# A change to a kernel

A Trainium2 kernel in Tile for eight cores. Each change is traced through the code before it is run; then its result is given, and at the end why.

## The inputs

From the reference program:

~~~python
kernel_name = 'mk_recurrent_d2_jaxref_r8_695a0a'
~~~

The reference program's inputs, by name, type and shape, before any split over the cores:

~~~text
L0_attn_x: bfloat16 [8, 512, 128]
L0_attn_Wq: bfloat16 [128, 128]
L0_attn_Wk: bfloat16 [128, 128]
L0_attn_Wv: bfloat16 [128, 128]
L0_attn_Wo: bfloat16 [128, 128]
L0_attn_bo: bfloat16 [128]
L0_attn_gamma: bfloat16 [128]
L0_attn_beta: bfloat16 [128]
L0_ffn_router_w: bfloat16 [8, 128]
L0_ffn_w1: bfloat16 [8, 512, 128]
L0_ffn_b1: bfloat16 [8, 512]
L0_ffn_w2: bfloat16 [8, 128, 512]
L0_ffn_b2: bfloat16 [8, 128]
L1_attn_Wqkv: bfloat16 [384, 128]
L1_attn_bqkv: bfloat16 [384]
L1_attn_Wd: bfloat16 [128, 128]
L1_attn_bd: bfloat16 [128]
L1_ffn_w_g: bfloat16 [128, 8]
L1_ffn_c_fc: bfloat16 [8, 128, 512]
L1_ffn_c_proj: bfloat16 [8, 512, 128]
~~~

## The kernel

This version passes the check below.

~~~python
import numpy as np
import concourse.bass as bass
import concourse.tile as tile
from concourse import mybir
from concourse.kernels.custom_comms.mesh import tile_mesh_allgather_device
f32 = mybir.dt.float32
f16 = mybir.dt.float16
b16 = mybir.dt.bfloat16
AF = mybir.ActivationFunctionType
ALU = mybir.AluOpType
AX = mybir.AxisListType
GROUPS = [list(range(8))]
CAP = 1280.0
BIG = -1.0e30
def input_shard_spec():
    return {"L0_attn_x": (("core_a", "core_b", "hbm"), None, None)}
def _consts(nc):
    import ml_dtypes
    p = np.arange(128)
    ident = np.eye(128, dtype=np.float32)
    mu = np.where(p[None, :] > p[:, None], BIG, 0.0).astype(np.float32)
    ms = np.where(p[None, :] <= p[:, None], BIG, 0.0).astype(np.float32)
    tri = (p[:, None] < p[None, :]).astype(np.float32)
    q = np.arange(32)
    mrep = np.tile(np.where(q[None, :] >= q[:, None], BIG, 0.0).astype(np.float32), (4, 16))
    irep = np.tile(np.eye(32, dtype=np.float32), (4, 16))
    ang = np.arange(512, dtype=np.float64).reshape(4, 128).T
    cs = np.stack([np.cos(ang), np.sin(ang)], 1).astype(np.float32).reshape(128, 8)
    rank = np.zeros((8, 128, 8), np.float32)
    for c in range(8):
        rank[c, :, :c] = 1.0
    b32 = np.concatenate([ident, cs], 1)
    bb = np.concatenate([ident, mu, ms, tri, mrep], 1).astype(ml_dtypes.bfloat16)
    bh = np.concatenate([ident, irep], 1).astype(np.float16)
    return (
        nc.inline_tensor(np.ascontiguousarray(b32), name="kc_b32"),
        nc.inline_tensor(np.ascontiguousarray(bb), name="kc_bb"),
        nc.inline_tensor(np.ascontiguousarray(bh), name="kc_bh"),
        nc.inline_tensor(rank, name="kc_rank"),
    )
def kernel(tc: tile.TileContext, ins: dict, outs: list) -> None:
    nc = tc.nc
    out = outs[0]
    pid = nc.sync.partition_id()
    b32_d, bb_d, bh_d, rank_d = _consts(nc)
    import contextlib
    with contextlib.ExitStack() as st:
        st.enter_context(nc.allow_low_precision(reason="fp16 and bf16 operands are chosen per stage"))
        cp = st.enter_context(tc.tile_pool(name="const", bufs=1))
        wp = st.enter_context(tc.tile_pool(name="work", bufs=2))
        ps = st.enter_context(tc.psum_pool(name="ps", bufs=2))
        def psum(tag, shape, dt=f32, bufs=2):
            return ps.tile(shape, dt, tag=tag, name=tag, bufs={"a": 2, "s2": 2, "c": 2}[tag])
        xb = cp.tile([128, 4, 128], b16, name="xb")
        nc.sync.dma_start(out=xb[:], in_=ins["L0_attn_x"][0].rearrange("(t p) d -> p t d", p=128))
        b32t = cp.tile([128, 136], f32, name="b32t")
        nc.scalar.dma_start(out=b32t[:], in_=b32_d[:, :])
        bbt = cp.tile([128, 1024], b16, name="bbt")
        nc.scalar.dma_start(out=bbt[:], in_=bb_d[:, :])
        bht = cp.tile([128, 640], f16, name="bht")
        id32 = b32t[:, 0:128]
        cosT = b32t[:, 128:132]
        sinT = b32t[:, 132:136]
        idb, mub, msb, trib = (bbt[:, 128 * i:128 * i + 128] for i in range(4))
        mrep = bbt[:, 512:1024]
        idh = bht[:, 0:128]
        irep = bht[:, 128:640]
        wA = cp.tile([128, 4, 128], b16, tag="wA", name="wA")
        for i, k in enumerate(("Wq", "Wv", "Wk", "Wo")):
            nc.sync.dma_start(out=wA[:, i], in_=ins["L0_attn_" + k][:, :])
        rw = cp.tile([8, 2, 128], b16, name="rw")
        nc.scalar.dma_start(out=rw[:, 0], in_=ins["L0_ffn_router_w"][:, :])
        nc.scalar.dma_start(out=rw[:, 1], in_=ins["L0_ffn_b2"][:, :])
        b1s = cp.tile([8, 512], b16, name="b1s")
        nc.scalar.dma_start(out=b1s[:], in_=ins["L0_ffn_b1"][:, :])
        w1s = cp.tile([128, 8, 4, 128], b16, tag="S1", name="w1s")
        w2s = cp.tile([128, 8, 512], b16, tag="G1", name="w2s")
        for e in range(0, 8, 2):
            nc.sync.dma_start(out=w1s[:, e:e + 2], in_=ins["L0_ffn_w1"][e:e + 2].rearrange("e (p c) d -> p e c d", c=4))
            nc.sync.dma_start(out=w2s[:, e:e + 2], in_=ins["L0_ffn_w2"][e:e + 2].rearrange("e d h -> d e h"))
        nc.sync.dma_start(out=bht[:], in_=bh_d[:, :])
        wqs = cp.tile([128, 4, 128], b16, name="wqs")
        nc.sync.dma_start(out=wqs[:, 0:3], in_=ins["L1_attn_Wqkv"].rearrange("(r p) d -> p r d", p=128))
        nc.sync.dma_start(out=wqs[:, 3], in_=ins["L1_attn_Wd"][:, :])
        cfc = cp.tile([128, 8, 512], b16, name="cfc")
        cpj = cp.tile([128, 8, 4, 128], b16, name="cpj")
        for e in range(0, 8, 4):
            nc.sync.dma_start(out=cfc[:, e:e + 4], in_=ins["L1_ffn_c_fc"][e:e + 4].rearrange("e d h -> d e h"))
            nc.sync.dma_start(out=cpj[:, e:e + 4], in_=ins["L1_ffn_c_proj"][e:e + 4].rearrange("e (p c) d -> p e c d", c=4))
        rmask = cp.tile([128, 8], f32, name="rmask")
        nc.sync.dma_start(out=rmask[:], in_=rank_d[bass.ds(pid, 1), :, :].rearrange("a p e -> (a p) e"))
        mhalf = cp.tile([128, 4], f32, name="mhalf")
        nc.gpsimd.memset(mhalf[:], -0.5)
        def layernorm(src, dst):
            stt = wp.tile([128, 4, 6], f32, tag="ln_st", name="ln_st")
            mv = wp.tile([128, 4, 2], f32, tag="ln_mv", name="ln_mv")
            rs = wp.tile([128, 4], f32, tag="ln_rs", name="ln_rs")
            rs2 = wp.tile([128, 4], f32, tag="ln_rs2", name="ln_rs2")
            for t in range(4):
                nc.vector.bn_stats(stt[:, t], src[:, t])
                nc.vector.bn_aggr(mv[:, t], stt[:, t])
            nc.vector.tensor_scalar(rs[:], mv[:, :, 1], 1e-5, None, op0=ALU.add)
            pw_ = nc.gpsimd.tensor_tensor(rs2[:], rs[:], mhalf[:], op=ALU.pow)
            for t in range(4):
                xl = nc.vector.tensor_scalar(dst[:, t], src[:, t], mv[:, t, 0:1], rs2[:, t:t + 1], op0=ALU.subtract, op1=ALU.mult)
            return pw_, xl
        def transpose4(src, n=4):
            p = psum("a", [128, 4, 128])
            for t in range(n):
                nc.tensor.transpose(p[:, t], src[:, t], id32)
            return p
        vec = cp.tile([128, 4, 128], b16, tag="vec", name="vec")
        for i, k in enumerate(("L0_attn_bo", "L0_attn_gamma", "L0_attn_beta", "L1_attn_bd")):
            nc.gpsimd.dma_start(out=vec[:, i], in_=ins[k][:].partition_broadcast(128))
        w32 = cp.tile([128, 4, 128], f32, tag="w32", name="w32")
        nc.scalar.copy(w32[:], wA[:])
        xn = cp.tile([128, 4, 128], f32, tag="xn", name="xn")
        pow0, xl0 = layernorm(xb, xn)
        with tc.issue_after(pow0.ins):
          bqkv = cp.tile([128, 384], b16, name="bqkv")
          nc.gpsimd.dma_start(out=bqkv[:], in_=ins["L1_attn_bqkv"][:].partition_broadcast(128))
          wg = cp.tile([128, 8], b16, name="wg")
          nc.gpsimd.dma_start(out=wg[:], in_=ins["L1_ffn_w_g"][:, :])
          oneb = cp.tile([128, 128], b16, name="oneb")
          nc.gpsimd.memset(oneb[:], 1.0)
          oneh = cp.tile([128, 2], f16, name="oneh")
          nc.gpsimd.memset(oneh[:], 1.0)
          rw32 = cp.tile([8, 2, 128], f32, tag="rw32", name="rw32")
          nc.gpsimd.tensor_copy(rw32[:], rw[:])
          vec32 = cp.tile([128, 4, 128], f32, name="vec32")
          nc.gpsimd.tensor_copy(vec32[:], vec[:])
          bqkv32 = cp.tile([128, 384], f32, name="bqkv32")
          nc.gpsimd.tensor_copy(bqkv32[:], bqkv[:])
          wg32 = cp.tile([128, 8], f32, name="wg32")
          nc.gpsimd.tensor_copy(wg32[:], wg[:])
          qaug = cp.tile([128, 4, 16, 32], f16, name="qaug")
          kaug = cp.tile([128, 4, 16, 32], f16, name="kaug")
          nc.gpsimd.memset(qaug[:], 0.0)
          nc.gpsimd.memset(kaug[:], 0.0)
          nc.gpsimd.memset(kaug[:, :, :, 8:9], 1.0)
          BD = [cp.tile([128, 16, 128], f16, name="BD%d" % g) for g in range(4)]
          for g in range(4):
              nc.gpsimd.memset(BD[g][:], 0.0)
        pT = transpose4(xn)
        xT32 = cp.tile([128, 512], f32, tag="xT32", name="xT32")
        xT16 = cp.tile([128, 512], f16, tag="xT16", name="xT16")
        nc.vector.tensor_copy(xT32[:], pT[:].rearrange("p t k -> p (t k)"))
        nc.scalar.copy(xT16[:], pT[:].rearrange("p t k -> p (t k)"))
        eq = cp.tile([128, 4, 128], f32, tag="eq", name="eq")
        vv = cp.tile([128, 4, 128], f32, tag="vv", name="vv")
        nmq = cp.tile([128, 4], f32, name="nmq")
        zq = cp.tile([128, 4], f32, name="zq")
        for tt in range(2):
            p = psum("a", [128, 2, 256])
            for u in range(2):
                t = 2 * tt + u
                nc.tensor.matmul(p[:, u], lhsT=xT32[:, 128 * t:128 * t + 128], rhs=w32[:, 0:2].rearrange("p a b -> p (a b)"), start=True, stop=True)
            nc.vector.tensor_reduce(nmq[:, 2 * tt:2 * tt + 2], p[:, :, 0:128], axis=AX.X, op=ALU.max, negate=True)
            for u in range(2):
                t = 2 * tt + u
                nc.scalar.activation(eq[:, t], p[:, u, 0:128], AF.Exp, bias=nmq[:, t:t + 1], accum_out=zq[:, t:t + 1])
            nc.vector.tensor_copy(vv[:, 2 * tt:2 * tt + 2], p[:, :, 128:256])
        pk = psum("a", [128, 512])
        nc.tensor.matmul(pk[:], lhsT=w32[:, 2], rhs=xT32[:], start=True, stop=True)
        nmk = cp.tile([128, 1], f32, name="nmk")
        zk = cp.tile([128, 1], f32, name="zk")
        nc.vector.tensor_reduce(nmk[:], pk[:], axis=AX.X, op=ALU.max, negate=True)
        ekT = cp.tile([128, 4, 128], f32, tag="ekT", name="ekT")
        exk = nc.scalar.activation(ekT[:].rearrange("p t k -> p (t k)"), pk[:], AF.Exp, bias=nmk[:], accum_out=zk[:])
        def router(xT, wr, nm):
            pr = psum("a", [128, 4, 8])
            for t in range(4):
                nc.tensor.matmul(pr[:, t], lhsT=xT[:, 128 * t:128 * t + 128], rhs=wr, start=True, stop=True)
            lg = cp.tile([128, 4, 8], f32, name=nm + "lg")
            nc.vector.tensor_copy(lg[:], pr[:])
            top = cp.tile([128, 4, 8], f32, name=nm + "top")
            for t in range(4):
                nc.vector.max(out=top[:, t], in_=lg[:, t])
            oh = cp.tile([128, 4, 16], f32, name=nm + "oh")
            sel = cp.tile([128, 4, 8], f32, name=nm + "sel")
            cw = cp.tile([128, 4, 8], f32, name=nm + "cw")
            z = cp.tile([128, 2, 4], f32, name=nm + "z")
            nc.vector.tensor_tensor(z[:, 0], top[:, :, 0], top[:, :, 1], op=ALU.subtract)
            nc.scalar.activation(z[:, 0], z[:, 0], AF.Tanh, scale=0.5)
            nc.vector.tensor_tensor(oh[:, :, 0:8], lg[:], top[:, :, 0:1].to_broadcast([128, 4, 8]), op=ALU.is_ge)
            nc.vector.tensor_tensor(sel[:], lg[:], top[:, :, 1:2].to_broadcast([128, 4, 8]), op=ALU.is_ge)
            nc.vector.tensor_tensor(oh[:, :, 8:16], sel[:], oh[:, :, 0:8], op=ALU.subtract)
            nc.vector.tensor_scalar(z[:, 1], z[:, 0], -0.5, 0.5, op0=ALU.mult, op1=ALU.add)
            nc.vector.tensor_scalar(z[:, 0], z[:, 0], 0.5, 0.5, op0=ALU.mult, op1=ALU.add)
            nc.vector.tensor_tensor(cw[:], oh[:, :, 0:8], z[:, 0].unsqueeze(2).to_broadcast([128, 4, 8]), op=ALU.mult)
            nc.vector.tensor_tensor(sel[:], oh[:, :, 8:16], z[:, 1].unsqueeze(2).to_broadcast([128, 4, 8]), op=ALU.mult)
            nc.vector.tensor_tensor(cw[:], cw[:], sel[:], op=ALU.add)
            return cw, oh
        p = psum("a", [128, 8])
        nc.tensor.transpose(p[:], rw32[:, 0], id32[0:8, 0:8])
        rwT = cp.tile([128, 8], f32, name="rwT")
        nc.vector.tensor_copy(rwT[:], p[:])
        cw_0, _ = router(xT32, rwT[:], "r0")
        with tc.issue_after(xl0.ins):
          w1T = cp.tile([128, 8, 4, 128], b16, tag="G2", name="w1T")
          w2T = cp.tile([128, 8, 4, 128], b16, tag="G3", name="w2T")
          b1T = cp.tile([128, 4, 8], f32, name="b1T")
          pb = psum("c", [128, 4, 8], b16)
          for c in range(4):
              nc.tensor.transpose(pb[:, c], b1s[:].rearrange("e (p c) -> e c p", c=4)[:, c], idb[0:8, 0:8])
          nc.vector.tensor_copy(b1T[:], pb[:])
          for e in range(8):
              pa = psum("c", [128, 4, 128], b16)
              for c in range(4):
                  nc.tensor.transpose(pa[:, c], w1s[:, e, c], idb)
              nc.vector.tensor_copy(w1T[:, e], pa[:])
              pa = psum("c", [128, 4, 128], b16)
              for c in range(4):
                  nc.tensor.transpose(pa[:, c], w2s[:, e].rearrange("d (p c) -> d c p", c=4)[:, c], idb)
              nc.scalar.copy(w2T[:, e], pa[:])
        p = transpose4(ekT)
        ek = cp.tile([128, 4, 128], f32, tag="ek", name="ek")
        nc.vector.tensor_copy(ek[:], p[:])
        p = transpose4(eq)
        eqT = cp.tile([128, 4, 128], f32, tag="eqT", name="eqT")
        nc.vector.tensor_copy(eqT[:], p[:])
        pc = psum("a", [128, 128])
        for t in range(4):
            nc.tensor.matmul(pc[:], lhsT=vv[:, t], rhs=ek[:, t], start=t == 0, stop=t == 3)
        ctT = cp.tile([128, 128], f32, name="ctT")
        nc.vector.tensor_copy(ctT[:], pc[:])
        rk = cp.tile([128, 1], f32, name="rk")
        nc.vector.reciprocal(rk[:], zk[:])
        rq = cp.tile([128, 4], f32, name="rq")
        nc.vector.reciprocal(rq[:], zq[:])
        pw = psum("a", [128, 128])
        nc.tensor.matmul(pw[:], lhsT=ctT[:], rhs=w32[:, 3], start=True, stop=True)
        cw0 = cp.tile([128, 128], f32, name="cw0")
        nc.vector.tensor_scalar(cw0[:], pw[:], rk[:], 128.0 ** -0.5, op0=ALU.mult, op1=ALU.mult)
        xnb = cp.tile([128, 4, 128], f32, tag="xnb", name="xnb")
        nc.gpsimd.tensor_tensor(xnb[:], xn[:], vec32[:, 0:1].to_broadcast([128, 4, 128]), op=ALU.add)
        po = psum("a", [128, 4, 128])
        s0 = cp.tile([128, 4, 128], f32, tag="s0", name="s0")
        for t in range(4):
            nc.tensor.matmul(po[:, t], lhsT=eqT[:, t], rhs=cw0[:], start=True, stop=True)
        for t in range(4):
            nc.vector.scalar_tensor_tensor(s0[:, t], po[:, t], rq[:, t:t + 1], xnb[:, t], op0=ALU.mult, op1=ALU.add)
        layernorm(s0, s0)
        nc.gpsimd.tensor_tensor(s0[:], s0[:], vec32[:, 1:2].to_broadcast([128, 4, 128]), op=ALU.mult)
        nc.gpsimd.tensor_tensor(s0[:], s0[:], vec32[:, 2:3].to_broadcast([128, 4, 128]), op=ALU.add)
        def moe(xT, lhs1, bias, lhs2, cw, acc):
            if bias is None:
                tmp8 = cp.tile([128, 8, 512], f16, tag="S1", name="tmp8")
            hq = {}
            for e in range(9):
                if e < 8:
                    hs = []
                    for c2 in range(2):
                        ph = [psum("c", [128, 512]) for u in range(2)] if bias is None else psum("s2", [128, 2, 512])
                        ph = [ph[u][:] if bias is None else ph[:, u] for u in range(2)]
                        for u in range(2):
                            nc.tensor.matmul(ph[u], lhsT=lhs1(e, 2 * c2 + u), rhs=xT[:], start=True, stop=True)
                        h = wp.tile([128, 2, 512], f16, tag="hh%d" % c2, name="hh%d" % c2)
                        for u in range(2):
                            if bias is not None:
                                last = nc.scalar.activation(h[:, u], ph[u], AF.Gelu, bias=bias[:, 2 * c2 + u, e:e + 1])
                            else:
                                last = nc.scalar.activation(h[:, u], ph[u], AF.Gelu)
                        hs += [h[:, 0], h[:, 1]]
                    hq[e] = hs
                if not e:
                    continue
                e -= 1
                hs = hq.pop(e)
                po = psum("a" if bias is None else "c", [128, 4, 128])
                for t in range(4):
                    for c in range(4):
                        nc.tensor.matmul(po[:, t], lhsT=hs[c][:, 128 * t:128 * t + 128], rhs=lhs2(e, c), start=c == 0, stop=c == 3)
                cwb = cw[:, :, e:e + 1].to_broadcast([128, 4, 128])
                if bias is not None:
                    for t in range(4):
                        nc.vector.scalar_tensor_tensor(acc[:, t], po[:, t], cw[:, t, e:e + 1], acc[:, t], op0=ALU.mult, op1=ALU.add)
                else:
                    tm = tmp8[:, e].rearrange("p (t d) -> p t d", t=4)
                    nc.scalar.copy(tm, po[:])
                    if e == 0:
                        nc.gpsimd.tensor_tensor(acc[:], tm, cwb, op=ALU.mult)
                    else:
                        tmp = wp.tile([128, 4, 128], f32, tag="mtmp", name="mtmp")
                        nc.gpsimd.tensor_tensor(tmp[:], tm, cwb, op=ALU.mult)
                        nc.gpsimd.tensor_tensor(acc[:], acc[:], tmp[:], op=ALU.add)
            return last
        acc0 = cp.tile([128, 4, 128], f32, tag="acc0", name="acc0")
        pcw = psum("a", [8, 4, 128])
        for t in range(4):
            nc.tensor.transpose(pcw[:, t], cw_0[:, t], id32)
        cwT = cp.tile([8, 4, 128], f32, tag="cwT", name="cwT")
        nc.vector.tensor_copy(cwT[:], pcw[:])
        pb2 = psum("a", [128, 4, 128])
        for t in range(4):
            nc.tensor.matmul(pb2[:, t], lhsT=cwT[:, t], rhs=rw32[:, 1], start=True, stop=True)
        nc.vector.tensor_copy(acc0[:], pb2[:])
        with tc.issue_after(exk.ins):
          moe(xT16, lambda e, c: w1T[:, e, c], b1T, lambda e, c: w2T[:, e, c], cw_0, acc0)
        u0 = cp.tile([128, 4, 128], f32, name="u0")
        th0 = cp.tile([128, 4, 128], f32, tag="g0th", name="th0")
        x1 = cp.tile([128, 4, 128], f32, name="x1")
        xn2 = cp.tile([128, 4, 128], f32, tag="xn", name="xn2")
        yT32 = cp.tile([128, 512], f32, tag="xT32", name="yT32")
        yT16 = cp.tile([128, 512], f16, tag="xT16", name="yT16")
        wqT = cp.tile([128, 3, 128], f16, name="wqT")
        wdT = cp.tile([128, 128], f16, name="wdT")
        pa = psum("c", [128, 4, 128], b16)
        for r in range(4):
            nc.tensor.transpose(pa[:, r], wqs[:, r], idb)
        nc.vector.tensor_copy(wqT[:], pa[:, 0:3])
        nc.vector.tensor_copy(wdT[:], pa[:, 3])
        qkv = cp.tile([128, 4, 384], f32, name="qkv")
        qk5 = qkv[:, :, 0:256].rearrange("p t (h d) -> p t h d", d=8)
        q4 = qkv[:, :, 0:128].rearrange("p t (h d) -> p t h d", d=8)
        k4 = qkv[:, :, 128:256].rearrange("p t (h d) -> p t h d", d=8)
        v4 = qkv[:, :, 256:384].rearrange("p t (h d) -> p t h d", d=8)
        stt = cp.tile([128, 4, 6], f32, name="st2")
        mv = cp.tile([128, 4, 2], f32, name="mv2")
        rs = cp.tile([128, 2, 4], f32, name="rs2")
        rt = cp.tile([128, 4, 4, 32], f32, name="rt")
        for hf in range(2):
            T = slice(2 * hf, 2 * hf + 2)
            nc.scalar.activation(th0[:, T], acc0[:, T], AF.Tanh, scale=0.5)
            nc.vector.tensor_tensor(u0[:, T], acc0[:, T], s0[:, T], op=ALU.mult)
            nc.vector.scalar_tensor_tensor(u0[:, T], th0[:, T], 1.0, u0[:, T], op0=ALU.add, op1=ALU.mult)
            nc.vector.scalar_tensor_tensor(x1[:, T], u0[:, T], 0.5, xb[:, T], op0=ALU.mult, op1=ALU.add)
            for t in range(2 * hf, 2 * hf + 2):
                nc.vector.bn_stats(stt[:, t], x1[:, t])
                nc.vector.bn_aggr(mv[:, t], stt[:, t])
            nc.vector.tensor_scalar(rs[:, 0, T], mv[:, T, 1], 1e-5, None, op0=ALU.add)
            nc.gpsimd.tensor_tensor(rs[:, 1, T], rs[:, 0, T], mhalf[:, T], op=ALU.pow)
        for hf in range(2):
            T = slice(2 * hf, 2 * hf + 2)
            C = slice(256 * hf, 256 * hf + 256)
            for t in range(2 * hf, 2 * hf + 2):
                nc.vector.tensor_scalar(xn2[:, t], x1[:, t], mv[:, t, 0:1], rs[:, 1, t:t + 1], op0=ALU.subtract, op1=ALU.mult)
            pT = psum("a", [128, 2, 128])
            for t in range(2):
                nc.tensor.transpose(pT[:, t], xn2[:, 2 * hf + t], id32)
            nc.scalar.copy(yT16[:, C], pT[:].rearrange("p t k -> p (t k)"))
            nc.vector.tensor_copy(yT32[:, C], pT[:].rearrange("p t k -> p (t k)"))
        for hf in range(2):
            T = slice(2 * hf, 2 * hf + 2)
            p = psum("s2", [128, 2, 512])
            for u in range(2):
                t = 2 * hf + u
                nc.tensor.matmul(p[:, u, 0:384], lhsT=yT16[:, 128 * t:128 * t + 128], rhs=wqT[:].rearrange("p a b -> p (a b)"), start=True, stop=True)
            nc.vector.tensor_tensor(qkv[:, T], p[:, :, 0:384], bqkv32[:].unsqueeze(1).to_broadcast([128, 2, 384]), op=ALU.add)
            ra, rb, rc, rd = (rt[:, i, T] for i in range(4))
            cb = cosT[:, T].unsqueeze(2).to_broadcast([128, 2, 32])
            sb = sinT[:, T].unsqueeze(2).to_broadcast([128, 2, 32])
            nc.gpsimd.tensor_tensor(ra, qk5[:, T, :, 0], cb, op=ALU.mult)
            nc.vector.tensor_tensor(rb, qk5[:, T, :, 1], sb, op=ALU.mult)
            nc.gpsimd.tensor_tensor(rc, qk5[:, T, :, 1], cb, op=ALU.mult)
            nc.vector.tensor_tensor(rd, qk5[:, T, :, 0], sb, op=ALU.mult)
            nc.vector.tensor_tensor(qk5[:, T, :, 0], ra, rb, op=ALU.subtract)
            nc.vector.tensor_tensor(qk5[:, T, :, 1], rc, rd, op=ALU.add)
            nc.vector.tensor_scalar(qaug[:, T, :, 0:8], q4[:, T], 8.0 ** -0.5, None, op0=ALU.mult)
            nc.gpsimd.tensor_copy(kaug[:, T, :, 0:8], k4[:, T])
        cw_1, oh = router(yT32, wg32[:], "r1")
        ohb = cp.tile([128, 4, 16], b16, name="ohb")
        nc.vector.tensor_copy(ohb[:], oh[:])
        pn = psum("a", [128, 5, 16])
        for t in range(4):
            for u in range(t):
                nc.tensor.matmul(pn[:, t], lhsT=oneb[:], rhs=ohb[:, u], start=u == 0, stop=False)
            nc.tensor.matmul(pn[:, t], lhsT=trib, rhs=ohb[:, t], start=t == 0, stop=True)
        for u in range(4):
            nc.tensor.matmul(pn[:, 4], lhsT=oneb[:], rhs=ohb[:, u], start=u == 0, stop=u == 3)
        rnk = cp.tile([128, 5, 16], f32, name="rnk")
        nc.vector.tensor_copy(rnk[:], pn[:])
        cnt = cp.tile([128, 8, 16], f32, name="cnt")
        mine = cp.tile([128, 16], f32, name="mine")
        nc.vector.tensor_copy(mine[:], rnk[:, 4])
        tile_mesh_allgather_device(tc, cnt[:], mine[:], "R p f -> S p R f", replica_groups=GROUPS)
        cm = cp.tile([128, 8, 16], f32, name="cm")
        nc.vector.tensor_tensor(cm[:], cnt[:], rmask[:].unsqueeze(2).to_broadcast([128, 8, 16]), op=ALU.mult)
        off = cp.tile([128, 16], f32, name="off")
        nc.vector.tensor_reduce(off[:], cm[:].rearrange("p r f -> p f r"), axis=AX.X, op=ALU.add)
        tot = cp.tile([128, 8], f32, name="tot")
        nc.vector.tensor_reduce(tot[:], cnt[:, :, 0:8].rearrange("p r f -> p f r"), axis=AX.X, op=ALU.add)
        nc.vector.tensor_tensor(off[:, 8:16], off[:, 8:16], tot[:], op=ALU.add)
        kp = cp.tile([128, 4, 16], f32, name="kp")
        nc.vector.tensor_tensor(kp[:], rnk[:, 0:4], off[:].unsqueeze(1).to_broadcast([128, 4, 16]), op=ALU.add)
        nc.vector.tensor_scalar(kp[:], kp[:], CAP, None, op0=ALU.is_lt)
        nc.vector.tensor_tensor(kp[:], kp[:], oh[:], op=ALU.mult)
        nc.vector.tensor_tensor(kp[:, :, 0:8], kp[:, :, 0:8], kp[:, :, 8:16], op=ALU.add)
        nc.vector.tensor_tensor(cw_1[:], cw_1[:], kp[:, :, 0:8], op=ALU.mult)
        qT = [cp.tile([128, 4, 128], f16, name="qT%d" % g) for g in range(4)]
        kT = [cp.tile([128, 4, 128], f16, name="kT%d" % g) for g in range(4)]
        def qk_transpose(src, dst, g, eng):
            p = psum("a", [128, 4, 128], f16)
            for t in range(4):
                nc.tensor.transpose(p[:, t], src[:, t, 4 * g:4 * g + 4].rearrange("p h d -> p (h d)"), idh)
            if eng is nc.scalar:
                nc.scalar.copy(dst[:], p[:])
            else:
                eng.tensor_copy(dst[:], p[:])
        for g in range(4):
            qk_transpose(qaug, qT[g], g, nc.vector)
            qk_transpose(kaug, kT[g], g, nc.scalar)
        acc1 = cp.tile([128, 4, 128], f32, name="acc1")
        cf4 = cfc[:].rearrange("d e (p c) -> d e c p", c=4)
        gelu_last = moe(yT16, lambda e, c: cf4[:, e, c], None, lambda e, c: cpj[:, e, c], cw_1, acc1)
        sg1 = cp.tile([128, 4, 128], f32, tag="acc0", name="sg1")
        nc.scalar.activation(sg1[:], acc1[:], AF.Tanh, scale=0.5)
        nc.gpsimd.tensor_scalar(sg1[:], sg1[:], 1.0, 0.5, op0=ALU.add, op1=ALU.mult)
        nc.gpsimd.tensor_tensor(sg1[:], sg1[:], acc1[:], op=ALU.mult)
        negm = cp.tile([128, 4, 16], f32, name="negm")
        def rowmax(g):
            for t in range(4):
                pp = [psum("s2", [128, 2, 512]) for _ in range(2)]
                for hh in range(4):
                    r = slice(32 * hh, 32 * hh + 8)
                    nc.tensor.matmul(pp[hh // 2][:, hh % 2, 0:128 * t + 128], lhsT=qT[g][r, t], rhs=kT[g][r, 0:t + 1].rearrange("p a b -> p (a b)"), start=True, stop=False, skip_group_check=True)
                for hh in range(4):
                    mm = nc.tensor.matmul(pp[hh // 2][:, hh % 2, 128 * t:128 * t + 128], lhsT=idb, rhs=mub, start=False, stop=True, skip_group_check=True)
                for hp in range(2):
                    h0 = 4 * g + 2 * hp
                    nc.vector.tensor_reduce(negm[:, t, h0:h0 + 2], pp[hp][:, :, 0:128 * t + 128], axis=AX.X, op=ALU.max, negate=True)
                yield mm
            nc.vector.tensor_copy(qaug[:, :, 4 * g:4 * g + 4, 8], negm[:, :, 4 * g:4 * g + 4])
            qk_transpose(qaug, qT[g], g, nc.vector)
            dgp = wp.tile([128, 4, 4, 9], f32, tag="dgp", name="dgp")
            nc.vector.tensor_tensor(dgp[:], qaug[:, :, 4 * g:4 * g + 4, 0:9], kaug[:, :, 4 * g:4 * g + 4, 0:9], op=ALU.mult)
            nc.vector.tensor_reduce(dg[:, :, 4 * g:4 * g + 4], dgp[:], axis=AX.X, op=ALU.add)
            yield mm
        dg = cp.tile([128, 4, 16], f32, name="dg")
        for g in range(3):
            for mm_last in rowmax(g):
                pass
        OFF = (0, 512, 896, 1152)
        ev = cp.tile([128, 4, 16, 8], f16, name="ev")
        ET = [cp.tile([128, 4, 1280], f16, tag="G%d" % g, name="ET%d" % g) for g in range(4)]
        A = [[cp.tile([128, 8, 8], f16, name="A%d_%d" % (c, I)) for I in range(4)] for c in range(2)]
        rz64 = [cp.tile([128, 4, 8], f32, name="rzs%d" % c) for c in range(2)]
        M64 = [cp.tile([128, 16, 64], f16, tag=("eq", "vv", "ekT", "ek")[g], name="M64_%d" % g) for g in range(4)]
        for g in range(4):
            for s_ in (1, 3):
                nc.gpsimd.memset(M64[g][32 * s_:32 * s_ + 32, :, 0:32], 0.0)
        QS = lambda s_: slice(32 * s_, 32 * s_ + 32)
        def exps(g):
            gs = slice(4 * g, 4 * g + 4)
            nc.scalar.activation(dg[:, :, gs], dg[:, :, gs], AF.Exp)
            for t in range(4):
                nc.gpsimd.tensor_tensor(ev[:, t, gs], v4[:, t, gs], dg[:, t, gs].unsqueeze(2).to_broadcast([128, 4, 8]), op=ALU.mult)
            for J in range(4):
                n = 512 - 128 * J
                if g == 0:
                    for hp in range(2):
                        pp = [psum("c", [128, 512]) for _ in range(2)]
                        for u in range(2):
                            hh = 2 * hp + u
                            r = slice(32 * hh, 32 * hh + 9)
                            nc.tensor.matmul(pp[u][:, 0:n], lhsT=kT[g][r, J], rhs=qT[g][r, J:4].rearrange("p a b -> p (a b)"), start=True, stop=False, skip_group_check=True)
                        for u in range(2):
                            nc.tensor.matmul(pp[u][:, 0:128], lhsT=idb, rhs=msb, start=False, stop=True, skip_group_check=True)
                        for u in range(2):
                            nc.scalar.activation(ET[g][:, 2 * hp + u, OFF[J]:OFF[J] + n], pp[u][:, 0:n], AF.Exp)
                    yield
                    continue
                pp = [psum("s2", [128, 2, 512]) for _ in range(2)]
                for hh in range(4):
                    r = slice(32 * hh, 32 * hh + 9)
                    nc.tensor.matmul(pp[hh // 2][:, hh % 2, 0:n], lhsT=kT[g][r, J], rhs=qT[g][r, J:4].rearrange("p a b -> p (a b)"), start=True, stop=False, skip_group_check=True)
                for hh in range(4):
                    nc.tensor.matmul(pp[hh // 2][:, hh % 2, 0:128], lhsT=idb, rhs=msb, start=False, stop=True, skip_group_check=True)
                for hp in range(2):
                    nc.scalar.activation(ET[g][:, 2 * hp:2 * hp + 2, OFF[J]:OFF[J] + n], pp[hp][:, :, 0:n], AF.Exp)
                yield
        QMo = cp.tile([128, 4, 2, 16, 32], f16, tag="S1", name="QMo")
        def inverse(g):
            pz = psum("a", [128, 4, 4])
            for I in range(4):
                for hh in range(4):
                    for J in range(I + 1):
                        o = OFF[J] + 128 * (I - J)
                        nc.tensor.matmul(pz[:, I, hh:hh + 1], lhsT=ET[g][:, hh, o:o + 128], rhs=oneh[:, 0:1], start=J == 0, stop=J == I)
            rz = cp.tile([128, 4, 4], f32, name="rz%d" % g)
            nc.vector.tensor_tensor(rz[:], pz[:], dg[:, :, 4 * g:4 * g + 4], op=ALU.add)
            nc.vector.reciprocal(rz[:], rz[:])
            nc.gpsimd.tensor_scalar(rz64[g // 2][:, :, 4 * (g % 2):4 * (g % 2) + 4], rz[:], 64.0, None, op0=ALU.mult)
            yield
            pe_ = psum("a", [128, 4, 4, 32])
            for J in range(4):
                for s_ in range(4):
                    o = OFF[J] + 32 * s_
                    nc.tensor.matmul(pe_[QS(s_), J], lhsT=idh[QS(s_), QS(s_)], rhs=ET[g][QS(s_), :, o:o + 32], start=True, stop=True, skip_group_check=True)
            QM = cp.tile([128, 2, 16, 32], f16, tag=("eqT", "xnb", "w32", "cwT")[g], name="QM")
            nc.vector.tensor_tensor(QM[:, 0], pe_[:].rearrange("p a b i -> p (a b) i"), rz[:].rearrange("p a b -> p (a b)").unsqueeze(2).to_broadcast([128, 16, 32]), op=ALU.mult)
            nc.vector.tensor_tensor(QMo[:, g, 1], QM[:, 0], irep.rearrange("p (a b) -> p a b", b=32), op=ALU.add)
            yield
            for k in range(5):
                Q = wp.tile([128, 16, 32], f16, tag="Q%d" % g, name="Q", bufs=1)
                nc.vector.transpose(Q[:].rearrange("p a b -> p (a b)"), QM[:, 0].rearrange("p a b -> p (a b)"))
                for s_ in range(4):
                    eng = nc.gpsimd if s_ == 3 else nc.vector
                    eng.tensor_copy(BD[g][QS(s_), :, QS(s_)], Q[QS(s_)])
                yield
                if k < 4:
                    QN = QMo[:, g] if k % 2 == 0 else cp.tile([128, 2, 16, 32], f16, tag=("eqT", "xnb", "w32", "cwT")[g], name="QM")
                if k == 4:
                    MT = wp.tile([128, 16, 32], f16, tag="MT%d" % g, name="MT", bufs=1)
                lo, hi = (0 if k < 4 else 1), (2 if k else 1)
                if g > 1:
                    pp = psum("s2", [128, 2, 8, 2, 32])
                for b in range(2):
                    fs = slice(8 * b, 8 * b + 8)
                    p = pp[:, b] if g > 1 else psum("ac"[b], [128, 8, 2, 32])
                    if k:
                        nc.tensor.matmul(p[:, :, 1], lhsT=idh, rhs=QM[:, 1, fs], start=True, stop=False, skip_group_check=True)
                    for f in range(8):
                        nc.tensor.matmul(p[:, f, lo:hi], lhsT=BD[g][:, 8 * b + f], rhs=QM[:, lo:hi, 8 * b + f], start=k == 0, stop=True, skip_group_check=True)
                    if k < 4:
                        nc.scalar.copy(QN[:, 0, fs], p[:, :, 0])
                    if k:
                        nc.scalar.copy(MT[:, fs] if k == 4 else QN[:, 1, fs], p[:, :, 1])
                QM = QN
                yield
            M = wp.tile([128, 16, 32], f16, tag="Q%d" % g, name="M", bufs=1)
            nc.vector.transpose(M[:].rearrange("p a b -> p (a b)"), MT[:].rearrange("p a b -> p (a b)"))
            nc.vector.tensor_tensor(M[:], M[:], rz[:].rearrange("p a b -> p (a b)").unsqueeze(2).to_broadcast([128, 16, 32]), op=ALU.mult)
            for s_ in range(4):
                c = 32 * (s_ % 2)
                (nc.gpsimd if s_ % 2 else nc.vector).tensor_copy(M64[g][QS(s_), :, c:c + 32], MT[QS(s_)])
            yield
            p = psum("a", [128, 16, 32])
            for s_ in (0, 2):
                for f in range(16):
                    nc.tensor.matmul(p[QS(s_ + 1), f], lhsT=ET[g][QS(s_), f % 4, OFF[f // 4] + 32 * s_ + 32:OFF[f // 4] + 32 * s_ + 64], rhs=M[QS(s_), f], start=True, stop=True, skip_group_check=True)
            U = wp.tile([128, 16, 32], f16, tag="U", name="U")
            nc.scalar.copy(U[QS(1)], p[QS(1)])
            nc.vector.tensor_copy(U[QS(3)], p[QS(3)])
            yield
            p = psum("a", [128, 16, 32])
            for s_ in (0, 2):
                for f in range(16):
                    nc.tensor.matmul(p[QS(s_), f], lhsT=U[QS(s_ + 1), f], rhs=MT[QS(s_ + 1), f], start=True, stop=True, skip_group_check=True)
            nc.scalar.copy(M64[g][QS(0), :, 32:64], p[QS(0)])
            nc.vector.tensor_copy(M64[g][QS(2), :, 32:64], p[QS(2)])
            yield
        def chain(c):
            pt = psum("c", [128, 4, 2, 8, 8])
            nc.vector.memset(pt[:], 0.0)
            for I in range(4):
                nc.tensor.matmul(pt[:, I, 0], lhsT=idh, rhs=ev[:, I, 8 * c:8 * c + 8], start=False, stop=False, skip_group_check=True)
                for J in range(I):
                    for h in range(8):
                        o = OFF[J] + 128 * (I - J)
                        nc.tensor.matmul(pt[:, I, 0, h], lhsT=ET[2 * c + h // 4][:, h % 4, o:o + 128], rhs=A[c][J][:, h], start=False, stop=J == I - 1, skip_group_check=True)
                Rt = wp.tile([128, 8, 8], f16, tag="R%d" % c, name="R")
                for s_ in range(2):
                    rr = slice(64 * s_, 64 * s_ + 64)
                    if s_:
                        for h in range(8):
                            nc.tensor.matmul(pt[rr, I, 0, h], lhsT=ET[2 * c + h // 4][0:64, h % 4, OFF[I] + 64:OFF[I] + 128], rhs=A[c][I][0:64, h], start=False, stop=True, skip_group_check=True)
                    nc.scalar.mul(Rt[rr], pt[rr, I, 0], 1.0 / 64)
                    yield
                    for h in range(8):
                        nc.tensor.matmul(pt[rr, I, 1, h], lhsT=M64[2 * c + h // 4][rr, 4 * I + h % 4], rhs=Rt[rr, h], start=False, stop=True, skip_group_check=True)
                    nc.vector.tensor_tensor(A[c][I][rr], pt[rr, I, 1], rz64[c][rr, I].unsqueeze(2).to_broadcast([64, 8, 8]), op=ALU.mult)
                    yield
        E_ = mybir.EngineType
        with tc.issue_after(mm_last.ins), tc.issue_after(gelu_last.ins):
            done, live, todo, ex = set(), [(None, rowmax(3))], list(range(4)), None
            while live or todo or ex is not None:
                if ex is None and todo:
                    ex, exg = exps(todo[0]), todo.pop(0)
                if ex is not None:
                    try:
                        next(ex)
                    except StopIteration:
                        ex = None
                        live.append((exg, inverse(exg)))
                        continue
                for it in list(live):
                    try:
                        next(it[1])
                    except StopIteration:
                        live.remove(it)
                        if it[0] is not None:
                            done.add(it[0])
                            c = it[0] // 2
                            if {2 * c, 2 * c + 1} <= done:
                                live.append((None, chain(c)))
        AT = cp.tile([128, 4, 128], f16, name="AT")
        for I in range(4):
            p = psum("a", [128, 128], f16)
            for c in range(2):
                nc.tensor.transpose(p[64 * c:64 * c + 64], A[c][I][:].rearrange("p h d -> p (h d)"), idh)
            nc.vector.tensor_copy(AT[:, I], p[:])
        p = psum("a", [128, 4, 128])
        for t in range(4):
            nc.tensor.matmul(p[:, t], lhsT=AT[:, t], rhs=wdT[:], start=True, stop=True)
        s1 = cp.tile([128, 4, 128], f32, tag="s0", name="s1")
        nc.vector.tensor_tensor(s1[:], p[:], vec32[:, 3:4].to_broadcast([128, 4, 128]), op=ALU.add)
        g1 = cp.tile([128, 4, 128], f32, tag="g0th", name="g1")
        nc.vector.tensor_tensor(g1[:], sg1[:], s1[:], op=ALU.mult)
        ob = cp.tile([128, 512], b16, name="ob")
        nc.vector.tensor_tensor(ob[:].rearrange("p (t d) -> p t d", t=4), g1[:], x1[:], op=ALU.add)
        every = cp.tile([128, 8, 512], b16, tag="S1", name="every")
        tile_mesh_allgather_device(tc, every[:], ob[:], "R p f -> S p R f", replica_groups=GROUPS)
        for r in range(8):
            eng = nc.sync if r % 2 == 0 else nc.scalar
            eng.dma_start(out=out[r].rearrange("(t p) d -> p t d", p=128), in_=every[:, r].rearrange("p (t d) -> p t d", t=4))
~~~

## The check

Each version is built for the chip and then run in the instruction-level simulator with its race detector on. The run must end, and the outputs must be finite and agree with the reference within bounds. A version can fail by a data race, a semaphore race, a deadlock, NaN or inf, wrong values, a read of memory that it has not written, or a refusal by the build. The simulator fills memory that was never written with NaN and refuses most reads of bytes that still belong to an earlier tile. Tile gives a tile its slot at its first write; tiles of one tag take their slots in the order in which the code first writes them, while other ready work may be reordered; a deadlock over slots is found when the kernel is built.

## Change 1, to the kernel above

~~~diff
--- before.py
+++ after.py
@@ -453,21 +453,18 @@
                         for u in range(2):
                             hh = 2 * hp + u
                             r = slice(32 * hh, 32 * hh + 9)
-                            nc.tensor.matmul(pp[u][:, 0:n], lhsT=kT[g][r, J], rhs=qT[g][r, J:4].rearrange("p a b -> p (a b)"), start=True, stop=False, skip_group_check=True)
-                        for u in range(2):
-                            nc.tensor.matmul(pp[u][:, 0:128], lhsT=idb, rhs=msb, start=False, stop=True, skip_group_check=True)
+                            nc.tensor.matmul(pp[u][:, 0:n], lhsT=kT[g][r, J], rhs=qT[g][r, J:4].rearrange("p a b -> p (a b)"), start=True, stop=True)
                         for u in range(2):
                             nc.scalar.activation(ET[g][:, 2 * hp + u, OFF[J]:OFF[J] + n], pp[u][:, 0:n], AF.Exp)
-                    yield
-                    continue
-                pp = [psum("s2", [128, 2, 512]) for _ in range(2)]
-                for hh in range(4):
-                    r = slice(32 * hh, 32 * hh + 9)
-                    nc.tensor.matmul(pp[hh // 2][:, hh % 2, 0:n], lhsT=kT[g][r, J], rhs=qT[g][r, J:4].rearrange("p a b -> p (a b)"), start=True, stop=False, skip_group_check=True)
-                for hh in range(4):
-                    nc.tensor.matmul(pp[hh // 2][:, hh % 2, 0:128], lhsT=idb, rhs=msb, start=False, stop=True, skip_group_check=True)
-                for hp in range(2):
-                    nc.scalar.activation(ET[g][:, 2 * hp:2 * hp + 2, OFF[J]:OFF[J] + n], pp[hp][:, :, 0:n], AF.Exp)
+                else:
+                    pp = [psum("s2", [128, 2, 512]) for _ in range(2)]
+                    for hh in range(4):
+                        r = slice(32 * hh, 32 * hh + 9)
+                        nc.tensor.matmul(pp[hh // 2][:, hh % 2, 0:n], lhsT=kT[g][r, J], rhs=qT[g][r, J:4].rearrange("p a b -> p (a b)"), start=True, stop=True)
+                    for hp in range(2):
+                        nc.scalar.activation(ET[g][:, 2 * hp:2 * hp + 2, OFF[J]:OFF[J] + n], pp[hp][:, :, 0:n], AF.Exp)
+                dgb = ET[g][:, :, OFF[J]:OFF[J] + 128]
+                nc.gpsimd.affine_select(out=dgb, in_=dgb, pattern=[[0, 4], [1, 128]], compare_op=ALU.is_gt, fill=0.0, base=0, channel_multiplier=-1)
                 yield
         QMo = cp.tile([128, 4, 2, 16, 32], f16, tag="S1", name="QMo")
         def inverse(g):
~~~

### Trace

1. The diff, in order.
 - Hunk a (`g == 0`): the score matmul into `pp[u][:, 0:n]` becomes `start=True, stop=True`, without `skip_group_check`. The `idb`/`msb` matmul into `pp[u][:, 0:128]` goes. PSUM tag "c" is still used, with two tiles of 2 KiB.
 - Hunk b: `yield` and `continue` in that branch go, and the other groups move into `else`.
 - Hunk c (`g > 0`): the same removal for tag "s2", `[128, 2, 512]`.
 - Hunk d: after both branches, a new `nc.gpsimd.affine_select` works in place on `ET[g][:, :, OFF[J]:OFF[J] + 128]`, fp16. It has no new tile and no new semaphore.

2. Control flow. The old `g == 0` path yielded once per J after both `hp` trips, then continued. The new path runs both `hp` trips, skips `else`, runs the select and yields once. For `g > 0` there was one yield per J, and there is still one. The generator therefore still suspends four times per group, so the interleaving with `inverse` and `chain` and the order of first writes per tag are unchanged. This closes by count.

3. PSUM groups. At J=0, n=512, and one matmul per bank writes 512 fp32 = 2 KiB, exactly one bank. At J=3, n=128. Each matmul is alone in its bank: `pp[u]` is a separate "c" tile, and `pp[hh // 2][:, hh % 2]` is one 2 KiB half of an "s2" tile. Does `start=True` in one half clear another open group? The Trainium skill's PSUM page says that the zero region is the one bank containing the output, so the other half is untouched. The group also opens and closes in one instruction, so dropping `skip_group_check` leaves nothing to complain about. The exp reads `0:n`, all of it written by the one matmul.

4. Row tiles. The four heads use partitions `32*hh` to `32*hh+9`, hence different row groups. Heads 0 and 1 of one "s2" tile write different banks, and the two tiles differ as well. Of these heads, no two row tiles share a bank at the same time. The removed `idb` matmuls used all 128 rows in the same banks, so removing them adds no overlap.

5. Which elements must be zero? `msb` is built from `ms = np.where(p[None, :] <= p[:, None], BIG, 0.0)`. With `lhsT=idb`, the product puts `msb[p, i]` at partition p, column i. Partition p is the key and column i the query; columns with i <= p got -1e30, and exp gave 0. The strictly later queries survived.

6. The select's arithmetic. The pattern is `[[0, 4], [1, 128]]`, base 0, `channel_multiplier=-1`, so the affine value is `0*hh + i - p`. With `is_gt` the element is kept where i - p > 0 and filled with 0.0 elsewhere.
 - p=0: i=0 gives 0 and is filled; i=1 to 127 are kept.
 - p=63: i=63 gives 0 and is filled; i=64 is kept.
 - p=127: i=127 gives 0, so the whole row is filled.
 These are the sets of step 5, the diagonal included. The head dimension has step 0, so all four heads get the same mask.

7. The region. `OFF = (0, 512, 896, 1152)`; the diagonal block of J sits at the first 128 columns of its run: 0:128, 512:640, 896:1024 and 1152:1280. The query run starts at J (`qT[g][r, J:4]`), so column 0 of the run is query 128*J, while partition 0 is key 128*J. Base 0 is right for every J, and the last column is 1279 of 1280. The shape `[128, 4, 128]` matches the pattern counts 4 and 128.

8. Operand legality. GpSimd touches `ET[g]`, an SBUF tile, and no PSUM. The operand starts at partition 0, fp16, at even byte offsets. In and out are the same access pattern, elementwise, so there is no shifted overlap.

9. Ordering. Is there a reader that could see the unmasked block? `inverse(g)` reads the diagonal block through `lhsT=ET[g][:, hh, o:o + 128]` with o=`OFF[J]` when I=J, through `rhs=ET[g][QS(s_), :, o:o + 32]`, and later for `U`. `chain` reads `ET[...][0:64, h % 4, OFF[I] + 64:OFF[I] + 128]`. All of these are traced after the select, because `inverse(exg)` is appended only on `StopIteration`. Tile records write-after-write on the exp and read-after-write for these matmuls. The in-place write comes after both `hp` exps (or both activations) for all four heads, and Tile adds the waits.

10. GpSimd neighbours. Before each select on that engine come the `ev` multiplies, which wait on the `dg` exp; after it come BD and M64 copies. Could a cycle form? The select waits on ACT. ACT's exps wait on PE, and PE on `qT`/`kT` and PSUM slots. The slots are released by the ACT reads, not by the select. No wait returns to GpSimd's later work. `issue_after(mm_last.ins)` and `issue_after(gelu_last.ins)` bind only PE and ACT instructions.

11. Numerical range. Does exp now see unmasked future keys? Yes. `negm` is the maximum over keys up to the query, because `mub` masks the rest, so for i < p the exponent is s(i,p) minus a causal maximum and may be positive. At J=0, query 0, the maximum is the score of key 0 alone, while 127 later keys are evaluated. fp16 overflows above 65504, at an exponent near 11.1. Scores are 8-term dot products scaled by `8.0 ** -0.5` from a normalised `xn2`. With weights of fan-in scale they have a spread near 1, and gaps stay around 5 to 8. For later queries the maximum covers many keys and the gap shrinks. The weight scale is set in `setup_float32`, which is not printed, so this stays open as a possibility.

12. If an overflow occurred, would it spread? The select picks the fill rather than multiplying, so an inf in a masked position becomes 0.0 before any matmul. No `accum_out` is attached to these exps; the sum `pz` is taken by matmul from the masked ET. Only a check on intermediate values could object.

13. Weighing. The mask geometry, the order and the banks all close. The riskiest new access is the in-place GpSimd write of the diagonal block between ACT's exp and PE's reads, closed by Tile's tracking in step 9. The remaining doubt is an fp16 overflow in the unmasked exp, which needs a gap above 11. The forecast is a pass, with inf on the way as the chief alternative.

Verdict before the run: it passes the check (chance of passing: 73 in 100).

### Result

The version produced NaN or inf.

~~~text
concourse.bass_interp.WorkerFailure: Worker process crashed during simulation: 1 (exit code 1), 2 (exit code 1), 3 (exit code 1), 4 (exit code 1), 5 (exit code 1), 6 (exit code 1), 7 (exit code 1), 8 (exit code 1)
Worker 1 raised bass_rust.NonfiniteError: dt.float32@c_1404_set:[[512, 128], [1, 512]]_acted has 174 nonfinite elements, 0.2655029296875%
(The other workers' errors are in this exception's `raised`, and on stderr.)
~~~

## Trying a fix

Step 11 names the fault: `_acted` is the Exp of a tag "c" tile, and 174 nonfinite of 128 x 512 elements (0.2655%) fits the `g == 0`, J=0 scores without `msb`. The unmasked exponent must be bounded before Exp, in the "s2" branch too.

~~~diff
--- before.py
+++ after.py
@@ -456,4 +456,5 @@
                             nc.tensor.matmul(pp[u][:, 0:n], lhsT=kT[g][r, J], rhs=qT[g][r, J:4].rearrange("p a b -> p (a b)"), start=True, stop=True)
                         for u in range(2):
+                            nc.vector.tensor_scalar(pp[u][:, 0:128], pp[u][:, 0:128], 10.0, None, op0=ALU.min)
                             nc.scalar.activation(ET[g][:, 2 * hp + u, OFF[J]:OFF[J] + n], pp[u][:, 0:n], AF.Exp)
                 else:
@@ -463,4 +464,5 @@
                         nc.tensor.matmul(pp[hh // 2][:, hh % 2, 0:n], lhsT=kT[g][r, J], rhs=qT[g][r, J:4].rearrange("p a b -> p (a b)"), start=True, stop=True)
                     for hp in range(2):
+                        nc.vector.tensor_scalar(pp[hp][:, :, 0:128], pp[hp][:, :, 0:128], 10.0, None, op0=ALU.min)
                         nc.scalar.activation(ET[g][:, 2 * hp:2 * hp + 2, OFF[J]:OFF[J] + n], pp[hp][:, :, 0:n], AF.Exp)
                 dgb = ET[g][:, :, OFF[J]:OFF[J] + 128]
~~~

Exp of at most 10 is about 22026, below 65504, and the select then zeroes those entries. Kept scores lie at or below zero apart from the fp16 rounding of `negm`, so 10.0 leaves them alone. No tile is added; VectorE may read and write fp32 PSUM, and Tile orders matmul, clamp and Exp. The remaining risk is the GpSimd select, which this run may not have reached. Chance of passing: 86 in 100.

The patched version passed the check.

The run bears out that unbounded exponents in the diagonal blocks caused the failure, and that GpSimd takes the select; the patched version was not run on a chip. It does not settle which limit was crossed, nor test the "s2" clamps alone. The patch removes the inf and keeps the select. The select writes 0.0 over the places that the clamp changes, so the clamp alters no value that `inverse` or `chain` should read: it only quiets the check. It puts 40 VectorE clamps where 64 `msb` matmuls stood, and each Exp waits for its clamp.

## Why change 1 failed

The check's own rule decides the case: NaN or inf in the result of this Exp is a failure, even where a later instruction overwrites it. Before the change, the `idb`/`msb` matmul added -1e30 wherever key p >= query i, so no exponent at those places could be large and positive. `mub` keeps later keys out of `negm`, which therefore never bounded them. Whether the limit crossed was fp32's (near 88.7) or the fp16 output's (near 11.1) is not settled.

On a chip the select would write `fill=0.0` over those places before `inverse` and `chain` read them, so only the checker objects (not run).

The trace in hindsight. Step 11 went wrong after reaching the right mechanism. It assumed "a spread near 1, and gaps stay around 5 to 8", but no printed line gives that scale. With the removed `msb` matmul gone, nothing bounded the exponent for keys that the maximum leaves out, so the step should have ranked inf above a pass.

Step 11 also took 65504 as the limit, though the message labels the result float32, and the patched version's clamp at 10.0 lies below both limits.

Step 12 rightly saw that the select discards an inf, and that "Only a check on intermediate values could object". The stated check covers this, yet step 13 still ranked it as the alternative. Steps 5 to 7 and 9 hold: the patched version passes with the select's geometry and order unchanged.

To carry over. When a mask moves from before an exp to after it, check whether the subtracted maximum covers the entries now left unmasked; if it does not, the subtraction does not bound the exp there, and in this check an inf counts even if a later select overwrites it.
